# A change to a kernel

A Trainium2 kernel in Tile for eight cores. Each change is traced through the code before it is run; then its result is given, and at the end why.

## The inputs

From the reference program:

~~~python
kernel_name = 'mk_sandwich_d1_jaxref_r4_ddfb4d'
~~~

The reference program's inputs, by name, type and shape, before any split over the cores:

~~~text
L0_attn_hidden_states: bfloat16 [16, 512, 256]
L0_attn_ln_gamma: bfloat16 [256]
L0_attn_ln_beta: bfloat16 [256]
L0_attn_W_qkv: bfloat16 [768, 256]
L0_attn_b_qkv: bfloat16 [768]
L0_attn_W_out: bfloat16 [256, 256]
L0_attn_b_out: bfloat16 [256]
L0_ffn_router_kernel_DE: bfloat16 [256, 8]
L0_ffn_kernel_gating_EDF: bfloat16 [8, 256, 512]
L0_ffn_kernel_up_EDF: bfloat16 [8, 256, 512]
L0_ffn_kernel_down_EFD: bfloat16 [8, 512, 256]
~~~

## The kernel

This version passes the check below.

~~~python
from contextlib import ExitStack
import concourse.bass as bass
from concourse import mybir
from concourse.masks import make_identity, make_upper_triangular
F = mybir.ActivationFunctionType
A = mybir.AluOpType
BF = mybir.dt.bfloat16
F32 = mybir.dt.float32
I32 = mybir.dt.int32
X = mybir.AxisListType.X
ET = mybir.EngineType
PSUM = bass.MemoryType.PSUM
CAP = 128
SLOTS = 8 * CAP
EPS = 1e-5
WARM = 5
QKV = 12
SAFE = 310.0
def input_shard_spec():
    return {"L0_attn_hidden_states": (("core_a", "core_b", "hbm"), None, None)}
def rsqrt(nc, pool, v, n, name):
    y = pool.tile([128, n], F32, name=name + "_y")
    t = pool.tile([128, n], F32, name=name + "_t")
    nc.vector.tensor_scalar(y[:].bitcast(I32), v.bitcast(I32), -0.5, float(0x5F3759DF), A.mult, A.add)
    for _ in range(2):
        nc.vector.tensor_tensor(t[:], y[:], y[:], A.mult)
        nc.vector.scalar_tensor_tensor(t[:], t[:], -0.5, v, A.mult, A.mult)
        nc.vector.scalar_tensor_tensor(y[:], t[:], 1.5, y[:], A.add, A.mult)
    return y
U = "step of a chain on one engine"
L = "the next step is a long one"
def wait(n, brief=(), least=1):
    for k in range(1, n + 1):
        yield
        if k >= least and brief and brief[0]:
            return
def weave(streams):
    left = [[iter(s), n, 0] for s, n in streams]
    while left:
        one = min(left, key=lambda z: (z[2] + 1) / z[1])
        try:
            next(one[0])
            one[2] += 1
        except StopIteration:
            left.remove(one)
def kernel(tc, ins, outs):
    nc = tc.nc
    x_in = ins["L0_attn_hidden_states"]
    out = outs[0]
    with ExitStack() as es:
        cst = es.enter_context(tc.tile_pool(name="cst", bufs=1))
        wk = es.enter_context(tc.tile_pool(name="wk", bufs=2))
        pp = es.enter_context(tc.tile_pool(name="pp", bufs=1, space=PSUM))
        def ps(tag, bufs, shape, dt=F32):
            return pp.tile(shape, dt, tag=tag, bufs=bufs, name=tag)
        def rot(shape, dt=F32):
            n = 1
            for k in shape[1:]:
                n *= k
            w = 1024 if dt == F32 else 2048
            whole = ps("s", 3, [128, w], dt)
            t = whole[:, 0:n]
            if len(shape) == 3:
                t = t.rearrange("p (a b) -> p a b", a=shape[1])
            elif len(shape) == 4:
                t = t.rearrange("p (a b c) -> p a b c", a=shape[1], b=shape[2])
            return t
        sbig = rot
        ctp = lambda shape, dt=F32: ps("ct", 1, shape, dt)
        yp = lambda shape, dt=F32: ps("y", 1, shape, dt)
        start = ExitStack()
        start.enter_context(tc.manual_schedule(engines={ET.PE, ET.Activation, ET.DVE}))
        x = cst.tile([128, 8, 256], BF, name="x")
        xf = x_in.rearrange("b s h -> (b s) h").rearrange("(i p j) h -> p i j h", p=128, j=2)
        wq = cst.tile([128, 6, 256], BF, name="wq")
        wqv = ins["L0_attn_W_qkv"].rearrange("(t p) h -> p t h", p=128)
        nc.sync.dma_start(out=x[:, 0:4, :].rearrange("p (i j) h -> p i j h", j=2), in_=xf[:, 0:2])
        nc.scalar.dma_start(out=wq[:], in_=wqv)
        nc.sync.dma_start(out=x[:, 4:8, :].rearrange("p (i j) h -> p i j h", j=2), in_=xf[:, 2:4])
        idb = cst.tile([128, 128], BF, name="idb")
        make_identity(nc, idb[:])
        io = cst.tile([128, 1], I32, name="io")
        nc.gpsimd.iota(io[:], pattern=[[0, 1]], base=0, channel_multiplier=1)
        idf = cst.tile([128, 128], F32, name="idf")
        make_identity(nc, idf[:])
        ones = cst.tile([1, 128], BF, name="ones")
        nc.gpsimd.memset(ones[:], 1.0)
        gb = cst.tile([128, 2, 2], BF, name="gb")
        bqp = cst.tile([128, 8], BF, name="bqp")
        bv = cst.tile([128, 2], BF, name="bv")
        rt = cst.tile([128, 2, 8], BF, name="rt")
        bo = cst.tile([1, 256], BF, name="bo")
        nc.vector.memset(bqp[:], 0.0)
        bqv = ins["L0_attn_b_qkv"]
        with nc.allow_non_contiguous_dma(reason="small vectors"):
            nc.scalar.dma_start(out=gb[:, 0, :], in_=ins["L0_attn_ln_gamma"].rearrange("(c p) -> p c", p=128))
            nc.scalar.dma_start(out=gb[:, 1, :], in_=ins["L0_attn_ln_beta"].rearrange("(c p) -> p c", p=128))
            for g in range(4):
                nc.sync.dma_start(
                    out=bqp[32 * g : 32 * g + 16, :],
                    in_=bqv[0:512].rearrange("(t g d) -> g d t", g=4, d=16)[g],
                )
            nc.gpsimd.dma_start(out=bv[:], in_=bqv[512:768].rearrange("(c p) -> p c", p=128))
            nc.gpsimd.dma_start(out=rt[:], in_=ins["L0_ffn_router_kernel_DE"].rearrange("(c p) e -> p c e", p=128))
        nc.gpsimd.dma_start(out=bo[:], in_=ins["L0_attn_b_out"][None, :])
        wo = cst.tile([128, 2, 256], BF, name="wo")
        nc.sync.dma_start(out=wo[:], in_=ins["L0_attn_W_out"].rearrange("(t p) h -> p t h", p=128))
        wg = cst.tile([128, 8, 2, 512], BF, name="wg")
        wu = cst.tile([128, 8, 2, 512], BF, name="wu")
        wd = cst.tile([128, 8, 4, 256], BF, name="wd")
        for e in range(8):
            nc.sync.dma_start(out=wg[:, e], in_=ins["L0_ffn_kernel_gating_EDF"][e].rearrange("(c p) f -> p c f", p=128))
            nc.sync.dma_start(out=wu[:, e], in_=ins["L0_ffn_kernel_up_EDF"][e].rearrange("(c p) f -> p c f", p=128))
            nc.sync.dma_start(out=wd[:, e], in_=ins["L0_ffn_kernel_down_EFD"][e].rearrange("(c p) f -> p c f", p=128))
        io2 = cst.tile([128, 1], I32, name="io2")
        nc.vector.tensor_single_scalar(io2[:], io[:], 31, A.bitwise_and)
        bko = cst.tile([128, 1], F32, name="bko")
        nc.vector.tensor_scalar(bko[:], io2[:], 16.0, None, A.is_equal)
        grp = cst.tile([128, 1], I32, name="grp")
        nc.vector.tensor_single_scalar(grp[:], io[:], 5, A.arith_shift_right)
        low = cst.tile([128, 1], F32, name="low")
        nc.vector.tensor_scalar(low[:], io2[:], 16.0, None, A.is_lt)
        sel = cst.tile([128, 32], BF, name="sel")
        nc.vector.memset(sel[:], 0.0)
        for g in range(4):
            nc.vector.tensor_scalar(sel[:, g : g + 1], grp[:], float(g), low[:, 0:1], A.is_equal, A.mult)
        half = cst.tile([128, 1], F32, name="half")
        nc.gpsimd.memset(half[:], -0.5)
        zero = cst.tile([128, 256], BF, name="zero")
        nc.gpsimd.memset(zero[:], 0.0)
        upper = cst.tile([128, 128], BF, name="upper")
        make_upper_triangular(nc, upper[:], 1.0, diag=False)
        onesq = cst.tile([128, 128], BF, name="onesq")
        nc.gpsimd.memset(onesq[:], 1.0)
        iot8 = cst.tile([128, 8], F32, name="iot8")
        nc.gpsimd.iota(iot8[:], pattern=[[1, 8]], base=0, channel_multiplier=0, allow_small_or_imprecise_dtypes=True)
        iotm = cst.tile([128, 128], BF, name="iotm")
        nc.gpsimd.iota(iotm[:], pattern=[[1, 128]], base=-256, channel_multiplier=0, allow_small_or_imprecise_dtypes=True)
        ebase = cst.tile([128, 2, 8], BF, name="ebase")
        for q in range(2):
            nc.gpsimd.tensor_scalar_mul(ebase[:, q, :], iot8[:], CAP / 128)
        inb = cst.tile([128, 4], F32, name="inb")
        for g in range(4):
            nc.vector.tensor_scalar(inb[:, g : g + 1], grp[:], float(g), None, A.is_equal)
        gbf = cst.tile([128, 2, 2], F32, name="gbf")
        nc.gpsimd.tensor_copy(gbf[:], gb[:])
        bqf = cst.tile([128, 8], F32, name="bqf")
        nc.gpsimd.tensor_copy(bqf[:], bqp[:])
        rtf = cst.tile([128, 2, 8], F32, name="rtf")
        nc.gpsimd.tensor_copy(rtf[:], rt[:])
        nc.gpsimd.tensor_scalar(bqf[:, 4:8], bqf[:, 4:8], bko[:, 0:1], None, A.add)
        wT = cst.tile([128, 2, 8, 4, 32], BF, name="wT")
        nc.vector.memset(wT[:, :, :, :, 16:32], 0.0)
        wvT = cst.tile([128, 2, 256], BF, name="wvT")
        woT = cst.tile([128, 2, 256], BF, name="woT")
        QM = [cst.tile([128, 4, 4, 512], BF, name=f"QM{b}") for b in range(2)]
        KT = cst.tile([128, 4, 1024], BF, name="KT")
        va = cst.tile([128, 8, 16, 32], BF, name="va")
        nc.gpsimd.memset(va[:, :, :, 17:32], 0.0)
        nc.gpsimd.memset(va[:, :, :, 16:17], 1.0)
        for c in range(2):
            p = sbig([128, 6, 128], BF)
            for o in range(6):
                nc.tensor.transpose(p[:, o, :], wq[:, o, 128 * c : 128 * c + 128], idb[:])
            nc.scalar.activation(
                wT[:, c, :, :, 0:16],
                p[:, 0:4, :].rearrange("p o (t g s) -> p (o t) g s", g=4, s=16),
                F.Copy,
            )
            nc.scalar.activation(wvT[:, c, :].rearrange("p (o s) -> p o s", o=2), p[:, 4:6, :], F.Copy)
        warm = ctp([128, 512])
        for _ in range(WARM):
            nc.tensor.matmul(warm[:], wT[:, 0, 0].rearrange("p g s -> p (g s)"), wT[:, 0, 0:4].rearrange("p t g s -> p (t g s)"), start=True, stop=True)
        st = cst.tile([128, 8, 6], F32, name="st")
        mv = cst.tile([128, 8, 2], F32, name="mv")
        xn = cst.tile([128, 8, 256], BF, name="xn")
        xa = cst.tile([128, 8, 256], F32, name="xa")
        xnT = cst.tile([128, 2, 1024], BF, name="xnT")
        btot = cst.tile([128, 256], F32, name="btot")
        flags = cst.tile([1, 8], I32, name="flags")
        qk2 = cst.tile([1, 2], F32, name="qk2")
        xs = [nc.dram_tensor(f"xs{i}", [SLOTS, 256], BF).ap() for i in range(4)]
        yd = [nc.dram_tensor(f"yd{i}", [SLOTS, 256], BF).ap() for i in range(3)]
        for i in range(4):
            nc.sync.dma_start(
                out=xs[i].rearrange("(s p) d -> p s d", p=128), in_=zero[:].unsqueeze(1).to_broadcast([128, SLOTS // 128, 256])
            )
        nrs = cst.tile([128, 8], F32, name="nrs")
        def ln1(b):
            t0 = 4 * b
            for t in range(t0, t0 + 4):
                nc.vector.bn_stats(st[:, t, :], x[:, t, :])
            for t in range(t0, t0 + 4):
                nc.vector.bn_aggr(mv[:, t, :], st[:, t, :])
            ve = cst.tile([128, 4], F32, name=f"ve{b}")
            nc.vector.tensor_scalar(ve[:], mv[:, t0 : t0 + 4, 1], 1.0 + EPS, EPS * EPS, A.mult, A.add)
            r12 = rsqrt(nc, cst, ve[:], 4, f"r12{b}")
            for i in range(4):
                t = t0 + i
                nc.vector.tensor_scalar(xn[:, t, :], x[:, t, :], mv[:, t, 0:1], r12[:, i : i + 1], A.subtract, A.mult)
        def xa_of(b):
            v1 = cst.tile([128, 4], F32, name=f"v1{b}")
            nc.vector.tensor_scalar_add(v1[:], mv[:, 4 * b : 4 * b + 4, 1], EPS)
            r1 = rsqrt(nc, cst, v1[:], 4, f"r1{b}")
            for i in range(4):
                t = 4 * b + i
                nc.gpsimd.tensor_scalar(xa[:, t, :], x[:, t, :], mv[:, t, 0:1], r1[:, i : i + 1], A.subtract, A.mult)
                nc.gpsimd.tensor_tensor(xa[:, t, :], xa[:, t, :], btot[:], A.add)
        def qkv(b):
            sl = slice(512 * b, 512 * b + 512)
            for c in range(2):
                p = rot([128, 512], BF)
                for t in range(4):
                    nc.tensor.transpose(p[:, 128 * t : 128 * t + 128], xn[:, 4 * b + t, 128 * c : 128 * c + 128], idb[:])
                nc.scalar.activation(
                    xnT[:, c, sl], p[:], F.Identity, bias=gbf[:, 1, c : c + 1], scale=gbf[:, 0, c : c + 1]
                )
            yield
            mm = wk.tile([128, 2], F32, name="mm")
            late = []
            now_ = 512 if b else 256
            qs = wk.tile([128, 2, SLOTS], BF, name="xT", bufs=2)[:].rearrange("p c (t q) -> p (c t) q", t=2)
            for k in range(2):
                nqk = yp([128, 512])
                for t in range(4):
                    p = rot([128, 512])
                    for c in range(2):
                        nc.tensor.matmul(
                            p[:], wT[:, c, 4 * k + t].rearrange("p g s -> p (g s)"), xnT[:, c, sl], start=(c == 0), stop=(c == 1)
                        )
                    if len(late) == 2:
                        late.pop(0)()
                    sq = wk.tile([128, 512], BF, name=("sq", "qt")[t % 2])
                    bias = bqf[:, 4 * k + t : 4 * k + t + 1]
                    if k == 0:
                        nc.scalar.activation(qs[:, t, :], p[:], F.Identity, bias=bias)
                        for g in range(4):
                            nc.vector.tensor_scalar_mul(QM[b][:, t, g, 0:now_], qs[:, t, 0:now_], inb[:, g : g + 1])
                        (nc.vector, nc.gpsimd)[b == 0].tensor_tensor(sq[:], qs[:, t, :], qs[:, t, :], A.mult)
                    else:
                        nc.vector.tensor_scalar_add(KT[:, t, sl], p[:], bias)
                        nc.scalar.activation(sq[:], p[:], F.Square, bias=bias)
                    def norm(t=t, k=k, sq=sq, nqk=nqk):
                        nc.tensor.matmul(nqk[32 * t : 32 * t + 32, :], sel[:], sq[:], start=True, stop=True, tile_position=(0, 32 * t))
                        if t == 3:
                            nc.vector.tensor_reduce(mm[:, k : k + 1], nqk[:], X, A.max)
                    late.append(norm)
                    yield
            for kp in range(2):
                p = rot([128, 2, 256])
                for j in range(2):
                    kt = 2 * kp + j
                    for c in range(2):
                        nc.tensor.matmul(
                            p[:, j, :], xnT[:, c, 512 * b + 128 * kt : 512 * b + 128 * kt + 128], wvT[:, c, :],
                            start=(c == 0), stop=(c == 1), skip_group_check=True,
                        )
                if late:
                    late.pop(0)()
                nc.scalar.activation(
                    va[:, 4 * b + 2 * kp : 4 * b + 2 * kp + 2, :, 0:16], p[:].rearrange("p j (h d) -> p j h d", d=16), F.Copy
                )
                yield
            nc.vector.tensor_tensor(mm[:, 0:1], mm[:, 0:1], mm[:, 1:2], A.mult)
            pm = rot([128, 128])
            nc.tensor.transpose(pm[0:1, :], mm[:, 0:1], idf[:])
            nc.vector.tensor_reduce(qk2[:, b : b + 1], pm[0:1, :], X, A.max)
            nc.vector.tensor_scalar(flags[:, b : b + 1], qk2[:, b : b + 1], qk2[:, 0:1], SAFE * SAFE, A.max, A.is_gt)
            yield
            if b == 0:
                for t in range(4):
                    for g in range(4):
                        nc.vector.tensor_scalar_mul(QM[b][:, t, g, 256:512], qs[:, t, 256:512], inb[:, g : g + 1])
        def guard(flag, parts):
            unsafe = nc.values_load(
                flags[0:1, flag : flag + 1], engines=[ET.PE, ET.DVE, ET.Activation, ET.Pool, ET.SP], min_val=0, max_val=1
            )
            with tc.If(unsafe > 0):
                nm = wk.tile([128, 4, 128], BF, name="nm", bufs=1)
                nc.vector.memset(nm[:], 0.0)
                for b, qa, qb in parts:
                    with tc.For_i(0, 4) as t, tc.For_i(qa, qb, 128) as q0:
                        kt = KT[:, bass.ds(t, 1), 512 * b : 512 * b + 512].rearrange("p a k -> p (a k)")
                        for h in range(2):
                            for g in range(2):
                                p = yp([128, 512])
                                qm = QM[b][:, bass.ds(t, 1), 2 * h + g, bass.ds(q0, 128)].rearrange("p a q -> p (a q)")
                                nc.tensor.matmul(p[:], qm, kt, start=True, stop=True)
                                col = 32 * (2 * h + g) + 16
                                nc.vector.tensor_reduce(nm[:, 2 * h + g, col : col + 1], p[:], X, A.max, negate=True)
                        pt = yp([128, 4, 128], BF)
                        for g in range(4):
                            nc.tensor.transpose(pt[:, g, :], nm[:, g, :], idb[:])
                        qm = QM[b][:, bass.ds(t, 1), :, bass.ds(q0, 128)].rearrange("p a g q -> p (a g) q")
                        nc.vector.tensor_tensor(qm, qm, pt[:], A.add)
        x1 = xa
        res = xn
        st8 = {}
        blocks = [(0, 0), (0, 256), (1, 0), (1, 256)]
        def ptile():
            return wk.tile([128, 1024], BF, name="pt", bufs=6)
        def tiles(i):
            b, q0 = blocks[i]
            return slice(4 * b + q0 // 128, 4 * b + q0 // 128 + 2)
        def attn(i):
            (b, q0), nq = blocks[i], 256
            kk = 256 // nq
            hh = 512 // nq
            cts = wk.tile([128, 4, 256], BF, name="cts", bufs=1)[:, :, 0:nq]
            pend = []
            ct = None
            def av(t):
                for kc in range(4):
                    for g in range(4):
                        nc.tensor.matmul(
                            ct[32 * g : 32 * g + 32, t % 2, :],
                            va[:, 4 * b + kc, 4 * t + g, :],
                            pend[kc // kk][:, kc % kk, g, :],
                            start=(kc == 0 and t % 2 == 0),
                            stop=(kc == 3),
                            skip_group_check=True,
                            tile_position=(0, 32 * g),
                        )
                del pend[: 4 // kk]
                if t % 2 == 1:
                    nc.vector.tensor_copy(cts[:, t - 1 : t + 1, :], ct[:])
            for t in range(4):
                for kp in range(4 // kk):
                    s = sbig([128, kk, 4, nq])
                    for kc in range(kk):
                        k0 = 512 * b + 128 * (kp * kk + kc)
                        for h in range(4 // hh):
                            r = slice(hh * h, hh * h + hh)
                            nc.tensor.matmul(
                                s[:, kc, r, :], KT[:, t, k0 : k0 + 128], QM[b][:, t, r, q0 : q0 + nq], start=True, stop=True
                            )
                    pt = ptile()[:].rearrange("p (k g q) -> p k g q", k=kk, g=4)
                    nc.scalar.activation(pt, s, F.Exp, scale=0.25)
                    pend.append(pt)
                    if kp == (1 if kk == 1 else 0) and t > 0:
                        if t % 2 == 1:
                            ct = ctp([128, 2, nq])
                        av(t - 1)
                    if kp < 2 and t == 0 and tail:
                        tail.pop(0)()
                    yield
            def end():
                av(3)
                st8[i] = cts
            tail.extend([end, lambda: side.append(posts(i))])
        def rsqrt_g(v, n, name):
            y = wk.tile([128, n], F32, name=name + "_y")
            t = wk.tile([128, n], F32, name=name + "_t")
            nc.vector.tensor_scalar(y[:].bitcast(I32), v.bitcast(I32), -0.5, float(0x5F3759DF), A.mult, A.add)
            yield U
            for _ in range(2):
                nc.vector.tensor_tensor(t[:], y[:], y[:], A.mult)
                yield U
                nc.vector.scalar_tensor_tensor(t[:], t[:], -0.5, v, A.mult, A.mult)
                yield U
                nc.vector.scalar_tensor_tensor(y[:], t[:], 1.5, y[:], A.add, A.mult)
                yield U
            return y
        def stats(src, nm, nt, power=False):
            m = wk.tile([128, 2, 2], F32, name=nm + "m")
            s6 = wk.tile([128, 2, 6], F32, name=nm + "s")
            for q in range(nt):
                nc.vector.bn_stats(s6[:, q, :], src[:, q, :])
            yield U
            for q in range(nt):
                nc.vector.bn_aggr(m[:, q, :], s6[:, q, :])
            v = wk.tile([128, nt], F32, name=nm + f"v{nt}")
            yield U
            nc.vector.tensor_scalar_add(v[:], m[:, 0:nt, 1], EPS)
            yield U
            if power:
                r = wk.tile([128, nt], F32, name=nm + "r")
                nc.gpsimd.tensor_tensor(r[:], v[:], half[:].to_broadcast([128, nt]), A.pow)
                yield U
            else:
                r = yield from rsqrt_g(v[:], nt, nm + f"r{nt}")
            return m, r
        def post(i):
            nq, nt, tl = 256, 2, tiles(i)
            cts = st8.pop(i)
            ctx = wk.tile([128, 2, 16, 16], BF, name="ctx", bufs=1)[:, 0:nt]
            p = rot([128, nt, 16, 32], BF)
            for q in range(nt):
                for t in range(4):
                    nc.tensor.transpose(
                        p[:, q, 4 * t : 4 * t + 4, :].rearrange("p h d -> p (h d)"), cts[:, t, 128 * q : 128 * q + 128], idb[:]
                    )
            rc = wk.tile([128, 2, 16], F32, name="rc", bufs=1)[:, 0:nt]
            nc.vector.reciprocal(rc, p[:, :, :, 16])
            yield U
            nc.vector.tensor_tensor(ctx, p[:, :, :, 0:16], rc.unsqueeze(3).to_broadcast([128, nt, 16, 16]), A.mult)
            yield from wait(2, past)
            p = rot([128, 2, nt, 128], BF)
            for c in range(2):
                for q in range(nt):
                    nc.tensor.transpose(p[:, c, q, :], ctx[:, q, 8 * c : 8 * c + 8, :].rearrange("p h d -> p (h d)"), idb[:])
            cT = wk.tile([128, 2, 2, 128], BF, name="cT", bufs=1)[:, :, 0:nt]
            nc.vector.tensor_copy(cT, p)
            yield from wait(2, past)
            po = rot([128, nt, 256])
            for q in range(nt):
                for c in range(2):
                    nc.tensor.matmul(po[:, q, :], cT[:, c, q, :], woT[:, c, :], start=(c == 0), stop=(c == 1), skip_group_check=True)
            tt_ = wk.tile([128, 2, 256], F32, name="tt_", bufs=1)[:, 0:nt]
            x1b = x1[:, tl, :]
            nc.vector.tensor_tensor(tt_, po, x1b, A.add)
            yield
            m, r = yield from stats(tt_, "la", nt, i < 2)
            for q in range(nt):
                nc.vector.tensor_scalar(tt_[:, q, :], tt_[:, q, :], m[:, q, 0:1], r[:, q : q + 1], A.subtract, A.mult)
            yield L
            nc.vector.tensor_tensor(x1b, tt_, x[:, tl, :], A.add)
            yield L
            m, r = yield from stats(x1b, "lb", nt, i < 2)
            xb = gr[i]["xb"][:]
            for q in range(nt):
                nc.gpsimd.tensor_scalar(xb[:, q, :], x1b[:, q, :], m[:, q, 0:1], r[:, q : q + 1], A.subtract, A.mult)
            yield from wait(5, past)
            p = rot([128, 2, nq])
            for q in range(nt):
                for c in range(2):
                    nc.tensor.transpose(p[:, c, 128 * q : 128 * q + 128], x1b[:, q, 128 * c : 128 * c + 128], idf[:])
            xTf = wk.tile([128, 2, 256], F32, name="xTf", bufs=1)[:, :, 0:nq]
            nc.vector.tensor_copy(xTf, p)
            yield from wait(2, past, 2)
            pl = rot([128, nt, 8])
            for q in range(nt):
                for c in range(2):
                    nc.tensor.matmul(
                        pl[:, q, :], xTf[:, c, 128 * q : 128 * q + 128], rtf[:, c, :], start=(c == 0), stop=(c == 1), skip_group_check=True
                    )
            lg = wk.tile([128, 2, 8], F32, name="lg")[:, 0:nt]
            m8 = wk.tile([128, 2, 8], F32, name="m8")[:, 0:nt]
            mi = wk.tile([128, 2, 8], mybir.dt.uint32, name="mi")[:, 0:nt]
            for q in range(nt):
                nc.vector.scalar_tensor_tensor(lg[:, q, :], nrs[:], m[:, q, 0:1], pl[:, q, :], A.mult, A.add)
            yield U
            for q in range(nt):
                nc.vector.max(m8[:, q, :], lg[:, q, :])
            yield U
            for q in range(nt):
                nc.vector.max_index(mi[:, q, :], m8[:, q, :], lg[:, q, :])
            yield U
            o12 = gr[i]["o12"][:]
            for k in range(2):
                nc.vector.tensor_tensor(
                    o12[:, k], iot8[:].unsqueeze(1).to_broadcast([128, nt, 8]), mi[:, :, k : k + 1].to_broadcast([128, nt, 8]), A.is_equal
                )
            yield U
            yield from route(i, o12)
            ng = wk.tile([128, 2, 9], F32, name="ng", bufs=1)[:, 0:nt]
            nc.vector.tensor_tensor(ng[:, :, 0:8], lg, m8[:, :, 0:1].to_broadcast([128, nt, 8]), A.subtract)
            nc.vector.tensor_tensor(ng[:, :, 8:9], m8[:, :, 1:2], m8[:, :, 0:1], A.subtract)
            ex = wk.tile([128, 2, 9], F32, name="ex", bufs=1)[:, 0:nt]
            sm = wk.tile([128, 2], F32, name="sm")[:, 0:nt]
            yield L
            for q in range(nt):
                nc.scalar.activation(ex[:, q, :], ng[:, q, :], F.Exp, scale=r[:, q : q + 1])
            yield
            nc.vector.tensor_reduce(sm, ex[:, :, 0:8], X, A.add)
            yield U
            rs = wk.tile([128, 2], F32, name="rs")[:, 0:nt]
            nc.vector.reciprocal(rs, sm)
            yield U
            dd = wk.tile([128, 2], F32, name="dd")[:, 0:nt]
            nc.vector.scalar_tensor_tensor(dd, ex[:, :, 8], 1.0, rs, A.subtract, A.mult)
            yield from wait(2, past)
            ed = wk.tile([128, 2], F32, name="ed")[:, 0:nt]
            nc.scalar.activation(ed, dd, F.Exp)
            yield
            w12 = gr[i]["w"][:]
            w1 = w12[:, 0]
            nc.vector.tensor_scalar(ed, ed, 1.0, 2.0, A.add, A.mult)
            yield U
            nc.vector.reciprocal(w1, ed)
            yield U
            nc.vector.tensor_scalar(w12[:, 1], w1, -1.0, 0.5, A.mult, A.add)
            yield U
            if i > 1:
                yield from spread(i, o12, w12)
        def spread(i, o12, w12):
            ow = wk.tile([128, 2, 2, 8], F32, name="ow", bufs=1)
            nc.vector.tensor_tensor(ow[:], o12, w12.unsqueeze(3).to_broadcast([128, 2, 2, 8]), A.mult)
            yield U
            wb = wk.tile([128, 2, 8], BF, name="wb", bufs=1)
            nc.vector.tensor_tensor(wb[:], ow[:, 0], ow[:, 1], A.add)
            yield from wait(2, past, 4 - i)
            gw = gr[i]["gw"]
            p = rot([128, 2, 8, 128], BF)
            for q in range(2):
                for e in range(8):
                    nc.tensor.transpose(p[:, q, e, :], gw[:, q, e, :], idb[:])
            back = wk.tile([128, 2, 8, 128], BF, name="back", bufs=2)
            for q in range(2):
                nc.scalar.copy(back[:, q], p[:, q])
            pw = rot([128, 8])
            for e in range(8):
                for q in range(2):
                    nc.tensor.matmul(
                        pw[:, e : e + 1], gw[:, q, e, :], wb[:, q, e : e + 1], start=(q == 0), stop=(q == 1), skip_group_check=True
                    )
            gr[i]["ws"] = ws = wk.tile([128, 8], F32, name="ws")
            nc.vector.tensor_copy(ws[:], pw)
            gr[i]["back"] = back
            yield
        def route(i, o12):
            g = gr[i]
            sel8 = wk.tile([128, 2, 8], BF, name="sel8")
            nc.vector.tensor_tensor(sel8[:], o12[:, 0], o12[:, 1], A.add)
            yield U
            yield from wait(2, past)
            pc = rot([128, 3, 8])
            based = i < 3
            if based:
                nc.tensor.matmul(pc[:, 0:2, :], onesq[:], ebase[:], start=True, stop=False, skip_group_check=True)
            nc.tensor.matmul(pc[:, 0, :], upper[:], sel8[:, 0, :], start=not based, stop=True, skip_group_check=True)
            nc.tensor.matmul(pc[:, 1, :], onesq[:], sel8[:, 0, :], start=not based, stop=False, skip_group_check=True)
            nc.tensor.matmul(pc[:, 1, :], upper[:], sel8[:, 1, :], start=False, stop=True, skip_group_check=True)
            for q in range(2):
                nc.tensor.matmul(pc[0:1, 2, :], onesq[:, 0:1], sel8[:, q, :], start=(q == 0), stop=(q == 1), skip_group_check=True)
            if based:
                sl_ = wk.tile([128, 2, 2, 8], F32, name="sl_", bufs=1)
                nc.vector.tensor_tensor(sl_[:], o12, pc[:, 0:2, :].unsqueeze(1).to_broadcast([128, 2, 2, 8]), A.mult)
                yield U
            m1 = wk.tile([1, 1], F32, name="m1")
            nc.vector.tensor_reduce(m1[:], pc[0:1, 2, :], X, A.max)
            if based:
                with nc.allow_low_precision(reason="one nonzero whole number in each sum"):
                    nc.vector.tensor_reduce(g["idx"][:], sl_[:], X, A.add)
                yield U
            if i > 1:
                pos = wk.tile([128, 2, 8, 2], BF, name="pos", bufs=1)
                twice = lambda v: v.unsqueeze(3).to_broadcast([128, 2, 8, 2])
                counts = pc[:, 0:2, :]
                if based:
                    from0 = wk.tile([128, 2, 8], F32, name="from0", bufs=1)
                    nc.vector.scalar_tensor_tensor(
                        from0[:], iot8[:].unsqueeze(1).to_broadcast([128, 2, 8]), -float(CAP), counts, A.mult, A.add
                    )
                    yield U
                    counts = from0[:]
                nc.vector.scalar_tensor_tensor(pos[:], twice(sel8[:]), -256.0, twice(counts), A.mult, A.add)
                yield L
                g["gw"] = gw = wk.tile([128, 2, 8, 128], BF, name="gw", bufs=1)
                for q in range(2):
                    nc.vector.tensor_tensor(
                        gw[:, q].rearrange("p e (s k) -> p e s k", k=2),
                        iotm[:].rearrange("p (s k) -> p s k", k=2).unsqueeze(1).to_broadcast([128, 8, 64, 2]),
                        pos[:, q].unsqueeze(2).to_broadcast([128, 8, 64, 2]), A.is_equal,
                    )
                    yield U if q else L
            if not based:
                ready[i] = now[0]
            nc.vector.tensor_scalar(flags[:, 2 + i : 3 + i], m1[:], float(CAP), None, A.is_gt)
            if not based:
                return
            sc = []
            for q in range(2):
                for k in range(2):
                    one = nc.gpsimd.indirect_dma_start(
                        out=g["xs"],
                        out_offset=bass.IndirectOffsetOnAxis(ap=g["idx"][:, k, q : q + 1], axis=0),
                        in_=g["xb"][:, q, :],
                        in_offset=None,
                        bounds_check=SLOTS - 1,
                        oob_is_err=False,
                    )
                    for o in sc:
                        tc.declare_no_dep(one.ins, o, reason="scatters of one block write different rows")
                    sc.append(one.ins)
            g["xl"] = xl = wk.tile([128, 8, 256], BF, name="xl", bufs=2)
            nc.sync.dma_start(out=xl[:], in_=g["xs"].rearrange("(s p) d -> p s d", p=128))
            ready[i] = now[0]
        gr = []
        for i in range(4):
            gr.append(
                dict(
                    o12=cst.tile([128, 2, 2, 8], F32, name=f"o12{i}"),
                    idx=cst.tile([128, 2, 2], I32, name=f"idx{i}"),
                    w=cst.tile([128, 2, 2], F32, name=f"w{i}"),
                    xb=cst.tile([128, 2, 256], BF, name=f"xb{i}"),
                    xs=xs[i],
                    yd=yd[i] if i < 3 else None,
                )
            )
        def dense(ids, into):
            xT, wf, y = {}, {}, {}
            for i in ids:
                g = gr[i]
                xT[i] = ptile()[:, 0:512].rearrange("p (c q) -> p c q", c=2)
                p = ctp([128, 2, 256], BF)[:]
                for c in range(2):
                    for q in range(2):
                        nc.tensor.transpose(p[:, c, 128 * q : 128 * q + 128], g["xb"][:, q, 128 * c : 128 * c + 128], idb[:])
                nc.vector.tensor_copy(xT[i], p)
                wf[i] = wk.tile([128, 2, 2, 8], F32, name=f"wf{i % 2}", bufs=1)
                nc.vector.tensor_tensor(wf[i][:], g["o12"][:], g["w"][:].unsqueeze(3).to_broadcast([128, 2, 2, 8]), A.mult)
                nc.vector.tensor_tensor(wf[i][:, 0], wf[i][:, 0], wf[i][:, 1], A.add)
                y[i] = ptile()[:].bitcast(F32).rearrange("p (q d) -> p q d", q=2)
                nc.vector.memset(y[i], 0.0)
            hh = ptile()[:].rearrange("p (f q) -> p f q", f=4)
            th = ptile()[:, 0:256]
            with tc.For_i(0, 8) as e:
                for i in ids:
                    for f in range(4):
                        p = ctp([128, 2, 256])[:]
                        for k, w in enumerate((wg, wu)):
                            for c in range(2):
                                nc.tensor.matmul(
                                    p[:, k, :],
                                    w[:, bass.ds(e, 1), c, 128 * f : 128 * f + 128].rearrange("p a f -> p (a f)"),
                                    xT[i][:, c, :], start=(c == 0), stop=(c == 1),
                                )
                        nc.scalar.activation(th, p[:, 0, :], F.Tanh, scale=0.5)
                        nc.vector.scalar_tensor_tensor(th, th, 1.0, p[:, 0, :], A.add, A.mult)
                        nc.vector.tensor_tensor(hh[:, f, :], th, p[:, 1, :], A.mult)
                    for q in range(2):
                        p = ctp([128, 256])[:]
                        for f in range(4):
                            nc.tensor.matmul(
                                p, hh[:, f, 128 * q : 128 * q + 128],
                                wd[:, bass.ds(e, 1), f, :].rearrange("p a d -> p (a d)"), start=(f == 0), stop=(f == 3),
                            )
                        nc.vector.scalar_tensor_tensor(
                            y[i][:, q, :], p, wf[i][:, 0, q, bass.ds(e, 1)], y[i][:, q, :], A.mult, A.add
                        )
            for i in ids:
                if into is not None:
                    nc.vector.tensor_copy(into, y[i])
                else:
                    run(out_ln(i, y[i], y[i], nc.vector))
        late = []
        count = [0]
        held = [False]
        def due(n, f, second=False):
            late.append((count[0] + n, f, second))
        def flush(end=None):
            while late and end is None and late[0][0] <= count[0]:
                late.pop(0)[1]()
            while end is not None and [z for z in late if z[2] == end]:
                z = [z for z in late if z[2] == end][0]
                late.remove(z)
                z[1]()
        def hurried(e, gate_in, up_in, down):
            p = [rot([128, 2, 4, 128]).rearrange("p k (f s) n -> p (k f) s n", s=4) for _ in range(2)]
            p = [[p[0][:, 0, 0:2, :], p[0][:, 1, 0:2, :]], [p[1][:, 0, 0:2, :], p[1][:, 0, 2:4, :]]]
            for k, (w, src) in enumerate(((wg, gate_in(e)), (wu, up_in(e)))):
                for f in range(4):
                    for c in range(2):
                        nc.tensor.matmul(
                            p[k][f // 2][:, f % 2, :], w[:, e, c, 128 * f : 128 * f + 128], src[:, c, :],
                            start=(c == 0), stop=(c == 1), skip_group_check=True,
                        )
            tile_ = lambda name, **k: [wk.tile([128, 4, 128], BF, name=name, **k)[:, 2 * h : 2 * h + 2, :] for h in range(2)]
            th, ub, a_, hh = tile_("th"), tile_("ub"), tile_("a_"), tile_("hh", bufs=4)
            tanh = [nc.scalar.activation(th[h], p[0][h], F.Tanh, scale=0.5) for h in range(2)]
            for h in range(2):
                nc.scalar.copy(ub[h], p[1][h])
            for h in range(2):
                one = nc.vector.scalar_tensor_tensor(a_[h], th[h], 1.0, p[0][h], A.add, A.mult)
                if h == 0:
                    tc.declare_no_dep(one.ins, tanh[1].ins, reason="they read different banks")
            for h in range(2):
                nc.vector.tensor_tensor(hh[h], a_[h], ub[h], A.mult)
            due(2, lambda: down(e, hh))
        def experts(gate_in, up_in, down, last=8):
            for e in range(8):
                if e == last:
                    hurried(e, gate_in, up_in, down)
                    count[0] += 1
                    unit()
                    tick()
                    yield
                    return
                pgu = rot([128, 2, 4, 128])
                for k, (w, src) in enumerate(((wg, gate_in(e)), (wu, up_in(e)))):
                    for f in range(4):
                        for c in range(2):
                            nc.tensor.matmul(
                                pgu[:, k, f, :], w[:, e, c, 128 * f : 128 * f + 128], src[:, c, :],
                                start=(c == 0), stop=(c == 1), skip_group_check=True,
                            )
                th = wk.tile([128, 4, 128], BF, name="th")
                nc.scalar.activation(th[:], pgu[:, 0], F.Tanh, scale=0.5)
                hh = wk.tile([128, 4, 128], BF, name="hh", bufs=4)
                up, cp = pgu[:, 1], None
                if past[0]:
                    ub = wk.tile([128, 4, 128], BF, name="ub")
                    cp = nc.scalar.copy(ub[:], up)
                    up = ub[:]
                a_ = wk.tile([128, 4, 128], BF, name="a_")
                one = nc.vector.scalar_tensor_tensor(a_[:], th[:], 1.0, pgu[:, 0], A.add, A.mult)
                if cp is not None:
                    tc.declare_no_dep(one.ins, cp.ins, reason="both only read the tile")
                tick(2, False)
                nc.vector.tensor_tensor(hh[:], a_[:], up, A.mult)
                flush()
                due(2, lambda e=e, hh=hh: down(e, hh))
                count[0] += 1
                unit()
                tick()
                yield
        def prep(i):
            gr[i]["xT"] = xT = wk.tile([128, 2, SLOTS], BF, name="xT", bufs=2)
            if i == 3:
                for c in range(2):
                    p = rot([128, SLOTS])
                    for h in range(2):
                        for q in range(2):
                            nc.tensor.matmul(
                                p[:, 512 * h : 512 * h + 512],
                                gr[i]["xb"][:, q, 128 * c : 128 * c + 128],
                                gr[i]["gw"][:, q, 4 * h : 4 * h + 4, :].rearrange("p e s -> p (e s)"),
                                start=(q == 0), stop=(q == 1),
                            )
                    (nc.vector.tensor_copy, nc.scalar.copy)[c](xT[:, c, :], p)
                return
            xl = gr[i]["xl"]
            p = rot([128, 2, SLOTS], BF)
            for c in range(2):
                for j in range(8):
                    nc.tensor.transpose(p[:, c, 128 * j : 128 * j + 128], xl[:, j, 128 * c : 128 * c + 128], idb[:])
            one = nc.vector.tensor_copy(xT[:, 0, :], p[:, 0, :])
            two = nc.scalar.copy(xT[:, 1, :], p[:, 1, :])
            tc.declare_no_dep(two.ins, one.ins, reason="they read different banks")
        def ffn_sorted(i):
            g = gr[i]
            xT = g["xT"]
            keep = {}
            def down_back(e, hh):
                y = rot([128, 256]) if e > (5 if i == 3 else 6) else ctp([128, 256])
                for f in range(4):
                    h = hh[f // 2][:, f % 2, :] if type(hh) is list else hh[:, f, :]
                    nc.tensor.matmul(y[:], h, wd[:, e, f, :], start=(f == 0), stop=(f == 3))
                held[0] = True
                while "back" not in g:
                    unit()
                    tick(4)
                ys = wk.tile([128, 512], BF, name=("sq", "qt")[e % 2])[:, 0:256]
                held[0] = False
                nc.scalar.activation(ys, y[:], F.Identity, scale=g["ws"][:, e : e + 1])
                due(1, lambda: back(e, ys), True)
            def back(e, ys):
                if e == 0:
                    keep["y"] = yp([128, 2, 256])
                for q in range(2):
                    nc.tensor.matmul(
                        keep["y"][:, q, :], g["back"][:, q, e, :], ys, start=(e == 0 and q == 0), stop=(e == 7), skip_group_check=True
                    )
                if e == 7:
                    y = keep["y"]
                    if i == 2:
                        y = wk.tile([128, 2, 256], F32, name="tt_", bufs=1)
                        nc.scalar.copy(y[:], keep["y"][:])
                    st8[("y", i)] = y
                    gone[i] = now[0]
            def down(e, hh):
                if e % 2 == 0:
                    held[0] = past[0] and e % 4 == 2
                    keep["y"] = (ctp if held[0] else yp)([128, 2, 256])
                y = keep["y"]
                for f in range(4):
                    nc.tensor.matmul(y[:, e % 2, :], hh[:, f, :], wd[:, e, f, :], start=(f == 0), stop=(f == 3), skip_group_check=True)
                if e % 2 == 1:
                    held[0] = False
                    ys = wk.tile([128, 512], BF, name=("sq", "qt")[e // 2 % 2])[:].rearrange("p (j d) -> p j d", j=2)
                    nc.scalar.copy(ys, y[:])
                    nc.scalar.dma_start(out=g["yd"][128 * e - 128 : 128 * e + 128, :].rearrange("(j p) d -> p j d", j=2), in_=ys)
                if e == 7:
                    gather()
            def gather():
                yg = wk.tile([128, 2, 2, 256], BF, name="yg", bufs=1)
                for q in range(2):
                    for k in range(2):
                        nc.gpsimd.indirect_dma_start(
                            out=yg[:, q, k, :],
                            out_offset=None,
                            in_=g["yd"],
                            in_offset=bass.IndirectOffsetOnAxis(ap=g["idx"][:, k, q : q + 1], axis=0),
                            bounds_check=SLOTS - 1,
                            oob_is_err=False,
                        )
                st8[("y", i)] = yg
                gone[i] = now[0]
            xe = lambda e: xT[:, :, CAP * e : CAP * e + CAP]
            yield from experts(xe, xe, down_back if i > 1 else down, 7 if i == 3 else 8)
        def combine(i):
            g, yg = gr[i], st8.pop(("y", i))
            y = wk.tile([128, 2, 256], F32, name="yv", bufs=1)
            for q in range(2):
                nc.gpsimd.tensor_scalar_mul(y[:, q, :], yg[:, q, 0, :], g["w"][:, 0, q : q + 1])
            yield
            for q in range(2):
                yield L
                nc.vector.scalar_tensor_tensor(y[:, q, :], yg[:, q, 1, :], g["w"][:, 1, q : q + 1], y[:, q, :], A.mult, A.add)
            yield L
            yield from out_ln(i, y, y, nc.gpsimd)
        def overflow(ids, col, into=None):
            full = nc.values_load(flags[0:1, col : col + 1], engines=[ET.PE, ET.DVE, ET.Activation, ET.Pool, ET.SP], min_val=0, max_val=1)
            with tc.If(full > 0):
                dense(ids, into)
        def out_ln(i, y, t_, eng):
            tl = tiles(i)
            m, r = yield from stats(y, "lc", 2, True)
            for q in range(2):
                eng.tensor_scalar(t_[:, q, :], y[:, q, :], m[:, q, 0:1], r[:, q : q + 1], A.subtract, A.mult)
            for q in range(2):
                eng.tensor_tensor(res[:, tl.start + q, :], t_[:, q, :], x1[:, tl.start + q, :], A.add)
        def run(g):
            for _ in g:
                pass
        ln1(0)
        first = qkv(0)
        next(first)
        ln1(1)
        for _ in range(QKV - 1):
            next(first)
        guard(0, [(0, 0, 256)])
        run(first)
        start.close()
        def misc():
            yield
            for c in range(2):
                p = rot([128, 2, 128], BF)
                for o in range(2):
                    nc.tensor.transpose(p[:, o, :], wo[:, o, 128 * c : 128 * c + 128], idb[:])
                nc.vector.tensor_copy(woT[:, c, :].rearrange("p (o s) -> p o s", o=2), p[:])
                yield
            pr = rot([128, 8])
            for c in range(2):
                nc.tensor.matmul(pr[:], onesq[:], rt[:, c, :], start=(c == 0), stop=(c == 1))
            nc.vector.tensor_scalar_mul(nrs[:], pr[:], -1.0)
            yield
            pb = rot([128, 256])
            for c in range(2):
                nc.tensor.matmul(pb[0:1, :], bv[:, c : c + 1], woT[:, c, :], start=(c == 0), stop=False)
            nc.tensor.matmul(pb[0:1, :], ones[0:1, 0:1], bo[:], start=False, stop=True)
            yield
            bt = cst.tile([1, 256], F32, name="bt")
            nc.vector.tensor_copy(bt[:], pb[0:1, :])
            bhi = cst.tile([1, 256], BF, name="bhi")
            nc.vector.tensor_copy(bhi[:], bt[:])
            blo = cst.tile([1, 256], BF, name="blo")
            nc.vector.tensor_tensor(blo[:], bt[:], bhi[:], A.subtract)
            yield
            pb2 = rot([128, 256])
            nc.tensor.matmul(pb2[:], ones[:], bhi[:], start=True, stop=False)
            nc.tensor.matmul(pb2[:], ones[:], blo[:], start=False, stop=True)
            nc.vector.tensor_copy(btot[:], pb2[:])
            xa_of(0)
            yield
            xa_of(1)
            yield from qkv(1)
        ev = [
            QM[i // 2][:].rearrange("p t g q -> p (t g q)")[:, 4096 * (i % 2) : 4096 * (i % 2) + 4096].rearrange("p (r n) -> p r n", r=8)
            for i in range(4)
        ]
        ov = out.rearrange("b s h -> (b s) h").rearrange("(r i p j) h -> i p r (j h)", p=128, i=4, j=2)
        incs = {}
        END = object()
        def step(g):
            while True:
                v = next(g, END)
                if v is END:
                    return False
                if v is not U and v is not L:
                    return True
        beside = []
        now = [0.0]
        def advance(z):
            v = next(z[0], END)
            if v is END:
                beside.remove(z)
            else:
                z[1], z[2] = v is not U and v is not L, v is L
        def unit():
            now[0] += 1.6
            if past[0]:
                for z in [z for z in beside if z[1]]:
                    z[1] = False
                    advance(z)
        def tick(n=2, long=True):
            if past[0]:
                for _ in range(n):
                    for z in [z for z in beside if not z[1] and (long or not z[2])]:
                        advance(z)
        def posts(i):
            yield from post(i)
        def part(i, j):
            if j is None:
                return i, ev[i], ov[i]
            w = slice(256 * j, 256 * j + 256)
            return i + j, ev[i][:, :, w], ov[i][:, :, w]
        def send(i, j=None):
            cc = col[0]
            k, to, _ = part(i, j)
            tl = tiles(i)
            mine = res[:, tl, :].rearrange("p t h -> p (t h)") if j is None else res[:, tl.start + j, :]
            incs[k] = cc.remote_dma_broadcast_einops(to, mine, remote_sem=cc.sems[k], repeat="R p f -> S p R f")
        def recv(i, j=None):
            cc = col[0]
            k, to, rows = part(i, j)
            cc.wait_inc(cc.sems[k], incs[k], acquire=[to])
            nc.sync.dma_start(out=rows, in_=to)
        def until(c):
            while not c():
                if past[0]:
                    unit()
                    tick(4)
                yield
        def close(i):
            while gone[i] is None or now[0] < gone[i] + (9, 7, 0)[i]:
                yield
            if i < 2:
                yield from combine(i)
            else:
                y = st8.pop(("y", i))
                yield U
                yield from out_ln(i, y, y, nc.gpsimd)
            yield from wait(1 if i else 3)
            while held[0]:
                yield
            overflow([i], 2 + i)
            send(i)
            yield from wait(2 if i else 4)
            recv(i)
        def prepare(i):
            if i < 4 and ready[i] is not None and now[0] >= ready[i] + (10 if i < 3 else 2) and "xT" not in gr[i]:
                prep(i)
        def filler():
            for i in range(4):
                yield from until(lambda: ready[i] is not None and (past[0] or now[0] >= ready[i] + 12))
                if "xT" not in gr[i]:
                    prep(i)
                    yield
                if i == 1:
                    yield from until(lambda: past[0])
                if i > 0:
                    beside.append([close(i - 1), True, False])
                for n, _ in enumerate(ffn_sorted(i)):
                    if n > 2:
                        prepare(i + 1)
                    yield
            flush(False)
            flush(True)
            while beside:
                unit()
                tick(4)
            y = st8[("y", 3)]
            overflow([3], 5, y[:])
            t_ = wk.tile([128, 2, 256], F32, name="tt_", bufs=1)
            m, r = yield from stats(y, "lc", 2, True)
            for j in range(2):
                nc.vector.tensor_scalar(t_[:, j, :], y[:, j, :], m[:, j, 0:1], r[:, j : j + 1], A.subtract, A.mult)
                nc.vector.tensor_tensor(res[:, 6 + j, :], t_[:, j, :], x1[:, 6 + j, :], A.add)
                send(3, j)
            for j in range(2):
                recv(3, j)
        past, col = [False], []
        side, tail = [], []
        ready, gone = [None] * 4, [None] * 4
        with tc.manual_schedule(engines={ET.PE, ET.Activation, ET.Pool, ET.SP}):
            fill = filler()
            side.append(misc())
            for i in range(4):
                for n, _ in enumerate(attn(i)):
                    for _ in range(2 if i == 0 and n in (1, 3, 5, 7, 9) else 1):
                        side[:] = [g for g in side if step(g)]
                    now[0] += 1.2
                    if i >= 2 and n % 2:
                        step(fill)
                if i == 0:
                    while side:
                        side[:] = [g for g in side if step(g)]
                    guard(1, [(0, 256, 512), (1, 0, 512)])
            step(fill)
            tail.pop(0)()
            tail.pop(0)()
            beside += [[g, False, False] for g in side]
            past[0] = True
            col.append(es.enter_context(tc.collective(replica_groups=[list(range(8))], shared_outs=[QM[0][:], QM[1][:]], sems=5)))
            with tc.manual_schedule(engines={ET.DVE}):
                while step(fill):
                    pass
~~~

## The check

Each version is built for the chip and then run in the instruction-level simulator with its race detector on. The run must end, and the outputs must be finite and agree with the reference within bounds. A version can fail by a data race, a semaphore race, a deadlock, NaN or inf, wrong values, a read of memory that it has not written, or a refusal by the build. The simulator fills memory that was never written with NaN and refuses most reads of bytes that still belong to an earlier tile. Tile gives a tile its slot at its first write; tiles of one tag take their slots in the order in which the code first writes them, while other ready work may be reordered; a deadlock over slots is found when the kernel is built.

## Change 1, to the kernel above

~~~diff
--- before.py
+++ after.py
@@ -228,7 +228,7 @@
                         nc.tensor.matmul(
                             p[:], wT[:, c, 4 * k + t].rearrange("p g s -> p (g s)"), xnT[:, c, sl], start=(c == 0), stop=(c == 1)
                         )
-                    if len(late) == 2:
+                    if len(late) == (2 if b else 3):
                         late.pop(0)()
                     sq = wk.tile([128, 512], BF, name=("sq", "qt")[t % 2])
                     bias = bqf[:, 4 * k + t : 4 * k + t + 1]
~~~

### Trace

1. The diff has one hunk, inside `qkv(b)`. The gate `if len(late) == 2:` becomes `len(late) == (2 if b else 3)`. For b=0 the pending `norm` closures wait one more trip before they are issued; for b=1 nothing alters. Touched: the `sq`/`qt` tiles of `wk` (2 slots each), the `nqk` tile from `yp` (tag "y", one slot), `mm` [128,2], and indirectly `qk2` and `flags`.

2. Trips of the b=0 loops. Number them n = 4k+t, from 0 to 7. Each trip tests the gate, makes `sq`, then does `late.append(norm)`.
   - n=0,1,2: lengths at the gate are 0, 1, 2, so nothing is popped.
   - n=3: length 3, norm 0 runs; after the append the length is 3 again.
   - n=4 to n=7: norms 1, 2, 3, 4 run.

   After n=7 the list holds norms 5, 6, 7. The old gate popped norms 0 to 5 on n=2 to n=7 and left 6 and 7.

3. Can the `sq`/`qt` slots deadlock with the longer hold? Names alternate by `("sq", "qt")[t % 2]`, so trip n takes the slot of trip n-4. At n=4 the third `sq` tile needs `sq` of trip 0 free, and its reader, norm 0, was issued at n=3. At n=7 the fourth `qt` tile needs norm 3, which is popped at that trip's gate, ahead of the write. The pop precedes `sq = wk.tile(...)` in each trip, so four slots carry it.

4. Does tag "y" with its single slot block? `nqk` of k=1 gets its slot at its first write, in norm 4, popped at n=7. Norm 3, whose `tensor_reduce(mm[:, k : k + 1], nqk[:], X, A.max)` is the last reader of the k=0 tile, was popped at n=6 by the list above. That corrects the placement in step 3: norm 3 is issued at n=6 (n-3 = 3), so at n=7 the slot is already free. The k=0 tile is released before norm 4 writes.

5. Who empties the three that are left? The only later consumer is in the value loop: `for kp in range(2): ... if late: late.pop(0)()`. It makes two trips. kp=0 runs norm 5 and kp=1 runs norm 6. Norm 7 stays in the list. `late` here is a local of `qkv`, distinct from the outer `late` that `flush` empties, and after the kp loop no line of `qkv` touches it. With the old gate the two trips matched the two leftovers exactly.

6. What does norm 7 carry? It is k=1, t=3. It holds the matmul into `nqk[96:128, :]`, and, through `if t == 3:`, the reduction into `mm[:, 1:2]`. Norm 3 writes `mm[:, 0:1]`. No other line writes column 1 of this `mm` tile, and it is the first tile of that tag, with no memset.

7. Next reader: `nc.vector.tensor_tensor(mm[:, 0:1], mm[:, 0:1], mm[:, 1:2], A.mult)`, issued unconditionally after the kp loop. It reads 128 partitions of column 1 that no instruction has written. The fill there is NaN, and the product would go on through `nc.tensor.transpose(pm[0:1, :], mm[:, 0:1], idf[:])`, into `qk2` and into `flags[:, 0:1]`, which `guard(0, ...)` loads.

8. Does the driver rescue it? `first` is advanced once by `next(first)`, then `QKV - 1` = 11 times. The yields are 1 + 8 + 2 + 1 = 12, so the `mm` product and `flags` are emitted before `guard(0, ...)`. `run(first)` then only emits the remaining `QM` multiplies. The yield count is unchanged, and no path calls norm 7.

9. For b=1 the gate is still 2, its two leftovers are popped by its own kp loop, and its `mm` is written in both columns. `qk2[:, 0:1]` is still used there as a bound, so the bad value would reach a second flag.

10. Weighing: slots and ordering hold; the lost norm 7 is certain on every schedule. The first event met is VectorE's read of the never-written `mm[:, 1:2]`; NaN is the nearest alternative label. The forecast is a failure by a read of unwritten memory.

Verdict before the run: it reads memory that it has not written, or goes out of bounds (chance of passing: 3 in 100).

### Result

The version read memory that it had not written, or went out of bounds.

~~~text
concourse.bass_interp.WorkerFailure: Worker process crashed during simulation: 1 (exit code 1), 2 (exit code 1), 3 (exit code 1), 4 (exit code 1), 5 (exit code 1), 6 (exit code 1), 7 (exit code 1), 8 (exit code 1)
Worker 1 raised RuntimeError: Attempt to read data for sbuf tensor mm_333 (id: 74) accessed memory that's uninitialized
(The other workers' errors are in this exception's `raised`, and on stderr.)
~~~

## Trying a fix

Step 7 found this fault: mm_333 is the block 0 tile `mm`, whose column 1 norm 7 alone writes. Three closures remain, but the two kp trips pop two. The drain must issue all three before the product; raising the drain keeps the longer hold.

~~~diff
--- before.py
+++ after.py
@@ -256,5 +256,5 @@
                             start=(c == 0), stop=(c == 1), skip_group_check=True,
                         )
-                if late:
+                while len(late) > 1 - kp:
                     late.pop(0)()
                 nc.scalar.activation(
~~~

For b=0 the first kp trip issues norms 5 and 6 and the second issues norm 7, so both columns of `mm` are written before the product. For b=1 each trip still issues one. Yield counts and tile sizes stay the same. The `sq`, `qt` and `y` slots are each released by an instruction issued before the next write needs them, so a deadlock hidden by the first fault is only a small risk. Chance of passing: 95 in 100.

The patched version passed the check.

The run confirms that the patched drain leaves no closure behind; it passed the check in the simulator and was not run on a chip. The patch cures the fault and adds no order beyond it. Norms 0 to 5 keep the hold of one more trip, but norms 6 and 7 are issued on kp=0 and kp=1, as before the change.

## Why change 1 failed

The rule comes from the code: each closure appended to `late` needs a pop before the instruction that reads its result. Before the change the gate left as many closures as the value loop makes trips, so `if late: late.pop(0)()` with one pop a trip was enough.

Not run: on a chip the column would hold leftover bytes, so the product, `qk2` and both flags that `guard` loads would rest on garbage.

The trace in hindsight. The forecast was right, and by the real cause. Steps 5 to 7 decided it, and their count holds: eight appends and seven pops. Step 4 says "That corrects the placement in step 3: norm 3 is issued at n=6"; this value is right, and step 3's "At n=7 the fourth `qt` tile needs norm 3, which is popped at that trip's gate" is false, since that gate issues norm 4. Step 1's "the pending `norm` closures wait one more trip before they are issued" is false of norm 7, which is never issued, as step 5 finds. Step 3's third `sq` tile at n=4 is right: `sq` tiles come on trips 0, 2 and 4. Step 8's twelve yields also recount; the product and the flags are emitted ahead of the twelfth, and so before `guard(0, ...)`. The result settles that the uninitialized read is met before any NaN. The patched version changed the drain alone and passed, which bears this cause out.

To carry over. When a change deepens a queue of deferred closures, count appends against pops through the drain loop, and check that the last closure, here the one that writes the result read next, is still issued before that read.
